# A change to a kernel

A Trainium2 kernel in Tile for eight cores. Each change is traced through the code before it is run; then its result is given, and at the end why.

## The inputs

From the reference program:

~~~python
kernel_name = 'mk_seq_postln_d1_jaxref_r8_28d2cb'
~~~

The reference program's inputs, by name, type and shape, before any split over the cores:

~~~text
L0_attn_x: bfloat16 [4, 1024, 128]
L0_attn_W_Q: bfloat16 [128, 128]
L0_attn_W_K: bfloat16 [128, 128]
L0_attn_W_V: bfloat16 [128, 128]
L0_attn_W_O: bfloat16 [128, 128]
L0_ffn_Wg: bfloat16 [128, 8]
L0_ffn_bg: bfloat16 [8]
L0_ffn_W1: bfloat16 [8, 128, 512]
L0_ffn_b1: bfloat16 [8, 512]
L0_ffn_W2: bfloat16 [8, 512, 128]
L0_ffn_b2: bfloat16 [8, 128]
~~~

## The kernel

This version passes the check below.

~~~python
import numpy as np
from contextlib import ExitStack
from concourse import bass, mybir
from concourse.masks import make_identity
BF = mybir.dt.bfloat16
F32 = mybir.dt.float32
A = mybir.AluOpType
F = mybir.ActivationFunctionType
AX = mybir.AxisListType
B, S, D, H, DK, E, HID = 4, 1024, 128, 16, 8, 8, 512
NQ = 512
NP = 3
SC = 1.0 / float(np.sqrt(8.0))
def input_shard_spec():
    return {"L0_attn_x": (("core_a", "core_b"), None, None)}
def _bf16(a):
    import ml_dtypes
    return np.ascontiguousarray(a.astype(np.float32)).astype(ml_dtypes.bfloat16)
def _tables():
    theta = 1.0 / 10000.0 ** (np.arange(0, DK, 2, dtype=np.float32) / DK)
    ang = np.arange(S, dtype=np.float32)[None, :] * theta.astype(np.float32)[:, None]
    cos, sin = np.cos(ang), np.sin(ang)
    cos8 = np.concatenate([cos, cos], 0)
    sin8 = np.concatenate([-sin, sin], 0)
    ktab = np.tile(np.concatenate([cos8, cos8, sin8, sin8], 0), (4, 1))
    qfull = np.tile(np.concatenate([cos8, sin8, cos8, sin8], 0), (4, 1))
    per = np.zeros((2, 128, NQ + 64), np.float32)
    rowid = np.zeros((2, 128, 4), np.float32)
    for p in range(2):
        q = np.arange(NQ)
        rows = 2 * q + p
        per[p, :, :256] = qfull[:, rows[:256]]
        per[p, :, 256:320] = rows[None, :64] >= np.arange(128)[:, None]
        per[p, :, 320:] = qfull[:, rows[256:]]
        rowid[p] = rows.reshape(4, 128).T
    return _bf16(ktab), _bf16(per), rowid
class K:
    pass
def kernel(tc, ins, outs):
    nc = tc.nc
    x = ins["L0_attn_x"]
    out = outs[0]
    ktab_np, per_np, rowid_np = _tables()
    ktab_d = nc.inline_tensor(ktab_np, name="ktab")
    per_d = nc.inline_tensor(per_np, name="pertab")
    rowid_d = nc.inline_tensor(rowid_np, name="rowidtab")
    st = ExitStack()
    with st:
        cp = st.enter_context(tc.sbuf_pool(name="const", bufs=1))
        wp = st.enter_context(tc.sbuf_pool(name="work", bufs=3))
        pa = st.enter_context(tc.psum_pool(name="pacc", bufs=2))
        pp = st.enter_context(tc.psum_pool(name="ps", bufs=3))
        cache = {}
        def acc_tile(shape, dt, name):
            return pa.tile(shape, dt, name=name, tag="acc")
        def ct(shape, dt, name):
            if name not in cache:
                cache[name] = cp.tile(shape, dt, name=name)
            return cache[name]
        ET = mybir.EngineType
        pro = ExitStack()
        pro.enter_context(tc.manual_schedule(engines={ET.PE, ET.DVE, ET.Activation, ET.Pool, ET.SP}))
        ident = cp.tile([128, 128], BF, name="ident")
        make_identity(nc, ident[:])
        zt = cp.tile([128, 2], BF, name="zt")
        nc.vector.memset(zt[:], 0.0)
        zp = acc_tile([2, 2], F32, "zp")
        nc.tensor.matmul(zp[:], lhsT=zt[:], rhs=zt[:], start=True, stop=True)
        par_pe = nc.tensor.partition_id() % 2
        nc.tensor.matmul(zp[:], lhsT=zt[:], rhs=zt[:], start=True, stop=True)
        wqk = cp.tile([128, 2, D], BF, name="wqk")
        xT = cp.tile([128, S], BF, name="xT")
        ktab = cp.tile([128, S], BF, name="ktabs")
        per = cp.tile([128, NQ + 64], BF, name="per")
        wvT = cp.tile([128, 128], BF, name="wvT")
        woT = cp.tile([128, 128], BF, name="woT")
        nc.scalar.dma_start(wqk[:, 0, :], ins["L0_attn_W_Q"][:, :])
        nc.scalar.dma_start(wqk[:, 1, :], ins["L0_attn_W_K"][:, :])
        xk = cp.tile([128, 8, D], BF, name="xk")
        xkv = x[0].rearrange("(t s) d -> s t d", s=128)
        nc.sync.dma_start(xk[:, 0:4, :], xkv[:, 0:4, :])
        pid = nc.sync.partition_id()
        par = pid % 2
        nc.sync.dma_start(per[:, 0:320], per_d[bass.ds(par, 1), :, 0:320].rearrange("o a b -> (o a) b"))
        nc.scalar.dma_start(ktab[:, 0:512], ktab_d[:, 0:512])
        wv = cp.tile([128, D], BF, name="wv")
        nc.sync.dma_start(wv[:], ins["L0_attn_W_V"][:, :])
        nc.sync.dma_start(xk[:, 4:8, :], xkv[:, 4:8, :])
        nc.sync.dma_start(ktab[:, 512:1024], ktab_d[:, 512:1024])
        nc.sync.dma_start(per[:, 320:576], per_d[bass.ds(par, 1), :, 320:576].rearrange("o a b -> (o a) b"))
        wo = cp.tile([128, D], BF, name="wo")
        nc.sync.dma_start(wo[:], ins["L0_attn_W_O"][:, :])
        xq = cp.tile([128, 2, 2, D], BF, name="xq")
        xv = x[0].rearrange("(c k p) d -> p k c d", c=4, p=2)
        nc.sync.dma_start(xq[:].rearrange("k h m d -> k (h m) d"), xv[bass.ds(par, 1)].rearrange("o k h f -> (o k) h f"))
        rowid = cp.tile([128, 4], F32, name="rowid")
        nc.sync.dma_start(rowid[:], rowid_d[bass.ds(par, 1)].rearrange("o a b -> (o a) b"))
        wg = cp.tile([128, E], BF, name="wg")
        nc.sync.dma_start(wg[:], ins["L0_ffn_Wg"][:, :])
        wgr0 = cp.tile([128, E], BF, name="wgr0")
        nc.sync.dma_start(wgr0[:], ins["L0_ffn_Wg"][0:1, :].rearrange("a b -> (a b)").partition_broadcast(128))
        b2 = cp.tile([E, D], BF, name="b2")
        nc.sync.dma_start(b2[:], ins["L0_ffn_b2"][:, :])
        w1 = cp.tile([128, E, HID], BF, name="w1")
        nc.sync.dma_start(w1[:], ins["L0_ffn_W1"][:, :, :].rearrange("e f h -> f e h"))
        w1r0 = cp.tile([128, E, HID], BF, name="w1r0")
        nc.sync.dma_start(w1r0[:], ins["L0_ffn_W1"][:, 0, :].partition_broadcast(128))
        w2 = cp.tile([128, E, 4, D], BF, name="w2")
        nc.sync.dma_start(w2[:], ins["L0_ffn_W2"][:, :, :].rearrange("e (c h) f -> h e c f", h=128))
        pq = cp.tile([128, H, 2, 2, 8], BF, name="pq")
        pk = cp.tile([128, H, 2, 2, 8], BF, name="pk")
        idv = ident[:].rearrange("d (h e) -> d h e", e=8)
        def build_perm(eng, a, b):
            for r in range(2):
                eng.tensor_copy(pq[:, a:b, r, 0, :], idv[:, a:b])
                eng.tensor_copy(pq[:, a:b, r, 1, 0:4], idv[:, a:b, 4:8])
                eng.tensor_copy(pq[:, a:b, r, 1, 4:8], idv[:, a:b, 0:4])
            for r in range(2):
                eng.tensor_copy(pk[:, a:b, 0, r, :], idv[:, a:b])
                eng.tensor_copy(pk[:, a:b, 1, r, 0:4], idv[:, a:b, 4:8])
                eng.tensor_copy(pk[:, a:b, 1, r, 4:8], idv[:, a:b, 0:4])
        build_perm(nc.gpsimd, 8, 16)
        va = cp.tile([128, 8, H, 32], BF, name="va")
        nc.gpsimd.memset(va[:, 0:4], 1.0)
        nc.gpsimd.memset(va[:, 4:8], 1.0)
        onec = cp.tile([128, 1], BF, name="onec")
        nc.gpsimd.memset(onec[:], 1.0)
        epsc = cp.tile([128, 1], F32, name="epsc")
        nc.gpsimd.memset(epsc[:], 1e-5)
        mhalf = cp.tile([128, 2], F32, name="mhalf")
        nc.gpsimd.memset(mhalf[:], -0.5)
        iot = cp.tile([128, 2, E], F32, name="iot")
        nc.gpsimd.iota(iot[:], pattern=[[0, 2], [1, E]], base=0, channel_multiplier=0, allow_small_or_imprecise_dtypes=True)
        mask = per[:, 256:320]
        x1h, x1l = [], []
        for part in range(2):
            th = cp.tile([128, 2, 128], BF, name=f"x1h{part}")
            nc.gpsimd.memset(th[:, :, 0:1], 1.0)
            tl = cp.tile([128, 2, 128], BF, name=f"x1l{part}")
            nc.gpsimd.memset(tl[:, :, 0:1], 0.0)
            x1h.append(th)
            x1l.append(tl)
        wgd = cp.tile([128, E], F32, name="wgd")
        wgh = cp.tile([128, E], BF, name="wgh")
        wgl = cp.tile([128, E], BF, name="wgl")
        nc.gpsimd.tensor_tensor(wgd[:], wg[:], wgr0[:], op=A.subtract)
        nc.gpsimd.tensor_copy(wgh[:], wgd[:])
        nc.gpsimd.tensor_tensor(wgl[:], wgd[:], wgh[:], op=A.subtract)
        nc.gpsimd.dma_start(wgh[0:1], ins["L0_ffn_bg"][:][None, :])
        wqp0 = cp.tile([128, 2, 128], BF, name="wqp0")
        wqpr = cp.tile([128, 2, 384], BF, name="wqpr")
        q2 = cp.tile([128, 4, NQ], BF, name="q2")
        k2 = cp.tile([128, 4, S], BF, name="k2")
        xTq = xT[:].rearrange("d (k p) -> d k p", p=2)
        def pad_mm(ps, a, b):
            for i, pm in enumerate((pq, pk)):
                nc.tensor.matmul(ps[:, i, 0:32 * (b - a)], lhsT=wqk[:, i, :], rhs=pm[:, a:b].rearrange("d h a b e -> d (h a b e)"), start=True, stop=True)
        def pad_g(g):
            w_ = acc_tile([128, 2, 128], F32, f"wps{g}")
            pad_mm(w_, 4 * g, 4 * g + 4)
            nc.vector.tensor_copy(wqpr[:, :, (g - 1) * 128:g * 128], w_[:])
        def xtrans(h):
            ps = acc_tile([128, 4, 128], BF, "xT_ps")
            for t in range(4):
                nc.tensor.transpose(ps[:, t, :], xk[:, 4 * h + t, :], ident[:])
            nc.vector.tensor_copy(xT[:, h * 512:(h + 1) * 512], ps[:].rearrange("d t s -> d (t s)"))
        def wtrans(dst, src, copy):
            ps = acc_tile([128, 128], BF, "wt_ps")
            nc.tensor.transpose(ps[:], src[:], ident[:])
            copy(dst[:], ps[:])
        def wpad(i, g):
            return wqp0[:, i, :] if g == 0 else wqpr[:, i, (g - 1) * 128:g * 128]
        def project_big(g, h):
            ps = pp.tile([128, 2, 512], F32, name="pj", tag="sc", offset=0)
            nc.tensor.matmul(ps[:, 0, 0:256].rearrange("p (k o) -> p k o", o=1), lhsT=wpad(0, g),
                             rhs=xTq[:, 256 * h:256 * h + 256, bass.ds(par_pe, 1)],
                             start=True, stop=True)
            nc.tensor.matmul(ps[:, 1, :], lhsT=wpad(1, g), rhs=xT[:, h * 512:(h + 1) * 512], start=True, stop=True)
            nc.vector.tensor_tensor(q2[:, g, h * 256:(h + 1) * 256], ps[:, 0, 0:256], per[:, h * 320:h * 320 + 256], op=A.mult)
            nc.vector.tensor_tensor(k2[:, g, h * 512:(h + 1) * 512], ps[:, 1, :], ktab[:, h * 512:(h + 1) * 512], op=A.mult)
        def project_k(g, h):
            pk_ = acc_tile([128, 512], F32, "pjk")
            nc.tensor.matmul(pk_[:], lhsT=wpad(1, g), rhs=xT[:, h * 512:(h + 1) * 512], start=True, stop=True)
            nc.vector.tensor_tensor(k2[:, g, h * 512:(h + 1) * 512], pk_[:], ktab[:, h * 512:(h + 1) * 512], op=A.mult)
        def project_q(gs, h):
            n = len(gs)
            pq_ = acc_tile([128, n, 256], F32, "pjq")
            for i, g in enumerate(gs):
                nc.tensor.matmul(pq_[:, i, :].rearrange("p (k o) -> p k o", o=1), lhsT=wpad(0, g),
                                 rhs=xTq[:, 256 * h:256 * h + 256, bass.ds(par_pe, 1)],
                                 start=True, stop=True)
            nc.vector.tensor_tensor(q2[:, gs[0]:gs[0] + n, h * 256:(h + 1) * 256], pq_[:],
                                    per[:, h * 320:h * 320 + 256].unsqueeze(1).broadcast_to([128, n, 256]), op=A.mult)
        def vproj(h, copy):
            ps = acc_tile([128, 4, 128], F32, "pv")
            for t in range(4):
                tt = 4 * h + t
                nc.tensor.matmul(ps[:, t, :], lhsT=xT[:, tt * 128:(tt + 1) * 128], rhs=wvT[:], start=True, stop=True)
            copy(va[:, 4 * h:4 * h + 4, :, 0:8], ps[:].rearrange("s t (h e) -> s t h e", e=8))
        o = cp.tile([128, 4, 128], BF, name="o")
        rz = cp.tile([128, 2, 2, H], F32, name="rz")
        class Acc:
            def __init__(self, part, gp):
                self.t = None
                self.part = part
                self.gp = gp
                self.first = [True] * 4
            def pv(self, rhs, t, g, j, q0, n):
                if self.t is None:
                    self.t = acc_tile([128, 2, 256], F32, f"acc{self.part}{self.gp}")
                nc.tensor.matmul(self.t[32 * j:32 * j + 32, g - 2 * self.gp, q0:q0 + n], lhsT=va[:, t, 4 * g + j, :], rhs=rhs,
                                 start=self.first[j], stop=True, skip_group_check=True)
                self.first[j] = False
            def normalize(self):
                part, gp = self.part, self.gp
                ob = wp.tile([128, 2, 256], BF, name="ob", bufs=2)
                nc.vector.tensor_copy(ob[:], self.t[:])
                yield
                tp_ = acc_tile([128, 2, 2, 4, 32], BF, "ob_ps")
                for c in range(2):
                    for gg in range(2):
                        nc.tensor.transpose(tp_[:, c, gg].rearrange("q j e -> q (j e)"), ob[:, gg, c * 128:(c + 1) * 128], ident[:])
                yield
                rv = rz[:, part, :, 8 * gp:8 * gp + 8]
                tv = tp_[:].rearrange("q c g j e -> q c (g j) e")
                nc.vector.reciprocal(rv, tv[:, :, :, 8])
                nc.vector.tensor_tensor(o[:, 2 * part:2 * part + 2, 64 * gp:64 * gp + 64].rearrange("p c (j e) -> p c j e", e=8),
                                        tv[:, :, :, 0:8], rv.unsqueeze(3).broadcast_to([128, 2, 8, 8]), op=A.mult)
        ahead = []
        def take():
            if not ahead:
                ahead.append([pp.tile([128, 2, 512], F32, name="sc", tag="sc", offset=0) for _ in range(2)])
            return ahead.pop()
        def warm(n):
            if not ahead:
                ahead.append([pp.tile([128, 2, 512], F32, name="sc", tag="sc", offset=0) for _ in range(2)])
            while n > 0:
                nc.tensor.matmul(ahead[0][0][:, 0, 0:min(n, 512)], lhsT=ident[:], rhs=xT[:, 0:min(n, 512)], start=True, stop=True)
                n -= 512
        def pair(acc, g, pieces, masked):
            base = 256 * acc.part
            sc = take()
            for (t, co, qo, n) in pieces:
                for j in range(4):
                    nc.tensor.matmul(sc[j // 2][:, j % 2, co:co + n],
                                     lhsT=k2[32 * j:32 * j + 32, g, t * 128:(t + 1) * 128],
                                     rhs=q2[32 * j:32 * j + 32, g, qo:qo + n],
                                     start=True, stop=True)
            pts, ms = [], []
            for jp in range(2):
                pt = wp.tile([128, 2, 512], BF, name="pt", bufs=10)
                nc.scalar.activation(pt[:], sc[jp][:], F.Exp, scale=SC)
                def msk(pt=pt):
                    v = pt[:].rearrange("p j (a b) -> p j a b", b=128)[:, :, 0:4:3, 0:64]
                    mv = mask.rearrange("p (a b c) -> p a b c", a=1, b=1).broadcast_to([128, 2, 2, 64])
                    (nc.gpsimd if acc.part or g == 1 else nc.vector).tensor_tensor(v, v, mv, op=A.mult)
                pts.append(pt)
                if masked:
                    ms.append(msk)
            def fin():
                for (t, co, qo, n) in pieces:
                    for j in range(4):
                        acc.pv(pts[j // 2][:, j % 2, co:co + n], t, g, j, qo - base, n)
            return ms, fin
        def odd_pair(acc, gp):
            part = acc.part
            sc = take()
            for gg in range(2):
                for i in range(2):
                    t = 4 * part + 2 * i + 1
                    for j in range(4):
                        nc.tensor.matmul(sc[j // 2][:, j % 2, gg * 128 + 64 * i:gg * 128 + 64 * i + 64],
                                         lhsT=k2[32 * j:32 * j + 32, 2 * gp + gg, t * 128:(t + 1) * 128],
                                         rhs=q2[32 * j:32 * j + 32, 2 * gp + gg, 64 * t:64 * t + 64],
                                         start=True, stop=True)
            pts, ms = [], []
            for jp in range(2):
                pt = wp.tile([128, 2, 4, 64], BF, name="pto", bufs=4)
                nc.scalar.activation(pt[:], sc[jp][:, :, 0:256].rearrange("p j (i c) -> p j i c", i=4), F.Exp, scale=SC)
                def msk(pt=pt):
                    mv = mask.rearrange("p (a b c) -> p a b c", a=1, b=1).broadcast_to([128, 2, 4, 64])
                    (nc.gpsimd if part or gp == 0 else nc.vector).tensor_tensor(pt[:], pt[:], mv, op=A.mult)
                pts.append(pt)
                ms.append(msk)
            def fin():
                for gg in range(2):
                    for i in range(2):
                        t = 4 * part + 2 * i + 1
                        for j in range(4):
                            acc.pv(pts[j // 2][:, j % 2, 2 * gg + i, :], t, 2 * gp + gg, j, 64 * t - 256 * part, 64)
            return ms, fin
        UA = [(0, 0, 0, 256), (1, 256, 128, 128), (2, 384, 128, 128)]
        UB = [[(0, 0, 256, 256), (1, 256, 256, 256)],
              [(2, 0, 256, 256), (3, 256, 256, 256)],
              [(4, 0, 256, 256), (5, 256, 384, 128), (6, 384, 384, 128)]]
        pvs_ = []
        def step(res):
            ms, f = res
            pvs_.append((ms, f))
        def drain(n):
            while len(pvs_) > n:
                ms, f = pvs_.pop(0)
                f()
        def emit_masks(hold=0):
            for ms, _ in pvs_[:len(pvs_) - hold]:
                while ms:
                    ms.pop(0)()
        def run(gen, n=99):
            for _ in range(n):
                if next(gen, StopIteration) is StopIteration:
                    break
        accs = {(p, gp): Acc(p, gp) for p in range(2) for gp in range(2)}
        def prep_w1(a, b):
            for e in range(a, b):
                nc.gpsimd.tensor_tensor(w1[:, e], w1[:, e], w1r0[:, e], op=A.subtract)
            if b == E:
                nc.gpsimd.dma_start(w1[0:1], ins["L0_ffn_b1"][:, :][None, :, :])
        def big_mm(g, h):
            ps = pp.tile([128, 2, 512], F32, name="pj", tag="sc", offset=0)
            nc.tensor.matmul(ps[:, 0, 0:256].rearrange("p (k o) -> p k o", o=1), lhsT=wpad(0, g),
                             rhs=xTq[:, 256 * h:256 * h + 256, bass.ds(par_pe, 1)],
                             start=True, stop=True)
            nc.tensor.matmul(ps[:, 1, :], lhsT=wpad(1, g), rhs=xT[:, h * 512:(h + 1) * 512], start=True, stop=True)
            return ps
        def big_mul(ps, g, h):
            nc.vector.tensor_tensor(q2[:, g, h * 256:(h + 1) * 256], ps[:, 0, 0:256], per[:, h * 320:h * 320 + 256], op=A.mult)
            nc.vector.tensor_tensor(k2[:, g, h * 512:(h + 1) * 512], ps[:, 1, :], ktab[:, h * 512:(h + 1) * 512], op=A.mult)
        build_perm(nc.vector, 0, 8)
        xtrans(0)
        w0 = acc_tile([128, 2, 128], F32, "wps0")
        pad_mm(w0, 0, 4)
        nc.scalar.copy(wqp0[:], w0[:])
        w1_ = acc_tile([128, 2, 128], F32, "wps1")
        pad_mm(w1_, 4, 8)
        nc.scalar.copy(wqpr[:, :, 0:128], w1_[:])
        pjq0 = pp.tile([128, 2, 512], F32, name="pjq0", tag="sc", offset=0)
        nc.tensor.matmul(pjq0[:, 0, 0:256].rearrange("p (k o) -> p k o", o=1), lhsT=wpad(0, 0),
                         rhs=xTq[:, 0:256, bass.ds(par_pe, 1)], start=True, stop=True)
        pjk0 = pp.tile([128, 2, 512], F32, name="pjk0", tag="sc", offset=0)
        nc.tensor.matmul(pjk0[:, 0, :], lhsT=wpad(1, 0), rhs=xT[:, 0:512], start=True, stop=True)
        nc.vector.tensor_tensor(q2[:, 0, 0:256], pjq0[:, 0, 0:256], per[:, 0:256], op=A.mult)
        for a_ in (0, 256):
            nc.vector.tensor_tensor(k2[:, 0, a_:a_ + 256], pjk0[:, 0, a_:a_ + 256], ktab[:, a_:a_ + 256], op=A.mult)
        pj1 = big_mm(1, 0)
        step(pair(accs[0, 0], 0, UA, True))
        big_mul(pj1, 1, 0)
        pad_g(2)
        emit_masks()
        step(pair(accs[0, 0], 1, UA, True))
        project_q([2], 0)
        project_k(2, 0)
        pad_g(3)
        emit_masks()
        pro.close()
        attm = ExitStack()
        st.enter_context(tc.manual_schedule(engines={ET.Activation}))
        st.enter_context(tc.manual_schedule(engines={ET.PE}))
        attv = ExitStack()
        attv.enter_context(tc.manual_schedule(engines={ET.Pool, ET.DVE}))
        steps = [("odd", 0, 0), (0, 2, 0), (0, 3, 0), ("odd", 0, 1),
                 (1, 0, 0), (1, 0, 1), (1, 1, 0), (1, 1, 1), (1, 0, 2), (1, 1, 2), ("odd", 1, 0),
                 (1, 2, 0), (1, 2, 1), (1, 2, 2), (1, 3, 2), ("odd", 1, 1), (1, 3, 0), (1, 3, 1)]
        def do_step(i):
            a, g, u = steps[i - 2]
            if a == "odd":
                step(odd_pair(accs[g, u], u))
            elif a == 0:
                step(pair(accs[0, g // 2], g, UA, True))
            else:
                step(pair(accs[1, g // 2], g, UB[u], u == 2))
            emit_masks(1)
        T = [K(), K()]
        T[0].eng, T[1].eng = nc.gpsimd, nc.gpsimd
        def lnstats(src, nm, ms=(0, 1)):
            stt = ct([128, 2, 6], F32, f"st{nm}")
            mv = ct([128, 2, 2], F32, f"mv{nm}")
            rs = ct([128, 2], F32, f"rs{nm}")
            a, b = ms[0], ms[-1] + 1
            for m in ms:
                nc.vector.bn_stats(stt[:, m, :], src[:, m, :])
            for m in ms:
                nc.vector.bn_aggr(mv[:, m, :], stt[:, m, :])
            nc.vector.tensor_scalar(rs[:, a:b], mv[:, a:b, 1], 1e-5, None, op0=A.add)
            nc.gpsimd.tensor_tensor(rs[:, a:b], rs[:, a:b], mhalf[:, a:b], op=A.pow)
            return mv, rs
        def post(part):
            k = T[part]
            n = str(part)
            k.ac = ct([128, 2, 128], F32, "ac" + n)
            k.live = set()
            oT_ps = acc_tile([128, 2, 128], BF, "oT_ps")
            for c in range(2):
                nc.tensor.transpose(oT_ps[:, c, :], o[:, 2 * part + c, :], ident[:])
            oT = ct([128, 256], BF, "oT" + n)
            nc.vector.tensor_copy(oT[:], oT_ps[:].rearrange("p c q -> p (c q)"))
            yield
            oTv = oT[:].rearrange("e (m k) -> e m k", m=2)
            y_ps = acc_tile([128, 2, 128], F32, "y_ps")
            for m in range(2):
                nc.tensor.matmul(y_ps[:, m, :], lhsT=oTv[:, m, :], rhs=woT[:], start=True, stop=True)
            xr = ct([128, 2, 128], F32, "xr" + n)
            nc.vector.tensor_tensor(xr[:], y_ps[:], xq[:, part], op=A.add)
            mv, rs = lnstats(xr, "a" + n)
            yield
            xh, xl = x1h[part], x1l[part]
            for m in range(2):
                nc.vector.tensor_scalar(xh[:, m, 1:128], xr[:, m, 1:128], mv[:, m, 0:1], rs[:, m:m + 1], op0=A.subtract, op1=A.mult)
            yield
            xT_ps = acc_tile([128, 1, 2, 128], BF, "xlT_ps")
            k.xf = ct([128, 2, 2, 128], BF, "xf" + n)
            for m in range(2):
                nc.tensor.transpose(xT_ps[:, 0, m, :], xh[:, m, :], ident[:])
            nc.vector.tensor_copy(k.xf[:, 0], xT_ps[:, 0])
            yield
            k.x1 = ct([128, 2, 128], F32, "x1" + n)
            for m in range(2):
                k.eng.tensor_scalar(k.x1[:, m, :], xr[:, m, :], mv[:, m, 0:1], rs[:, m:m + 1], op0=A.subtract, op1=A.mult)
            k.eng.tensor_tensor(xl[:, :, 1:128], k.x1[:, :, 1:128], xh[:, :, 1:128], op=A.subtract)
            yield
            xL_ps = acc_tile([128, 2, 128], BF, "xL_ps")
            for m in range(2):
                nc.tensor.transpose(xL_ps[:, m, :], xl[:, m, :], ident[:])
            nc.vector.tensor_copy(k.xf[:, 1], xL_ps[:])
            yield
            lg_ps = acc_tile([128, 2, E], F32, "lg_ps")
            for m in range(2):
                nc.tensor.matmul(lg_ps[:, m, :], lhsT=k.xf[:, 0, m, :], rhs=wgh[:], start=True, stop=False)
                nc.tensor.matmul(lg_ps[:, m, :], lhsT=k.xf[:, 0, m, :], rhs=wgl[:], start=False, stop=False)
                nc.tensor.matmul(lg_ps[:, m, :], lhsT=k.xf[:, 1, m, :], rhs=wgh[:], start=False, stop=True)
            lg = ct([128, 2, E], F32, "lg" + n)
            nc.vector.tensor_copy(lg[:], lg_ps[:])
            mx = ct([128, 2, 8], F32, "mx" + n)
            ix = ct([128, 2, 8], mybir.dt.uint32, "ix" + n)
            for m in range(2):
                nc.vector.max(mx[:, m, :], lg[:, m, :])
            ex = ct([128, 2, E], F32, "exl" + n)
            th = ct([128, 2, E], F32, "th" + n)
            nc.vector.tensor_tensor(ex[:], lg[:], mx[:, :, 0:1].broadcast_to([128, 2, E]), op=A.subtract)
            yield
            nc.scalar.activation(th[:], ex[:], F.Tanh, scale=0.5)
            for m in range(2):
                nc.vector.max_index(ix[:, m, :], mx[:, m, :], lg[:, m, :])
            ixf = ct([128, 2, 2], F32, "ixf" + n)
            nc.vector.tensor_copy(ixf[:], ix[:, :, 0:2])
            m0 = ct([128, 2, E], F32, "m0" + n)
            m1 = ct([128, 2, E], F32, "m1" + n)
            nc.vector.tensor_tensor(m0[:], iot[:], ixf[:, :, 0:1].broadcast_to([128, 2, E]), op=A.is_equal)
            nc.vector.tensor_tensor(m1[:], iot[:], ixf[:, :, 1:2].broadcast_to([128, 2, E]), op=A.is_equal)
            nc.vector.tensor_tensor(m0[:], m0[:], m1[:], op=A.add)
            nc.vector.tensor_scalar(m1[:], m0[:], 1e-8, None, op0=A.add)
            yield
            nc.vector.tensor_scalar(ex[:], th[:], -1.0, 1.0, op0=A.mult, op1=A.add)
            nc.vector.reciprocal(ex[:], ex[:])
            nc.vector.scalar_tensor_tensor(ex[:], th[:], 1.0, ex[:], op0=A.add, op1=A.mult)
            nc.vector.tensor_tensor(m1[:], m1[:], ex[:], op=A.mult)
            den = ct([128, 2], F32, "den" + n)
            nc.vector.tensor_reduce(den[:], m1[:], op=A.add, axis=AX.X)
            nc.vector.tensor_tensor(m0[:], m0[:], ex[:], op=A.mult)
            nc.vector.reciprocal(den[:], den[:])
            k.sel = ct([128, 2, E], F32, "sel" + n)
            nc.vector.tensor_tensor(k.sel[:], m0[:], den[:].unsqueeze(2).broadcast_to([128, 2, E]), op=A.mult)
            selb = ct([128, 2, E], BF, "selb" + n)
            nc.vector.tensor_copy(selb[:], k.sel[:])
            yield
            sT_ps = acc_tile([E, 2, 128], BF, "sT_ps")
            for m in range(2):
                nc.tensor.transpose(sT_ps[:, m, :], selb[:, m, :], ident[:])
            sT = ct([E, 2, 128], BF, "sT" + n)
            nc.vector.tensor_copy(sT[:], sT_ps[:])
            yield
            bb_ps = acc_tile([128, 2, 128], F32, "bb_ps")
            for m in range(2):
                nc.tensor.matmul(bb_ps[:, m, :], lhsT=sT[:, m, :], rhs=b2[:], start=True, stop=True)
            nc.vector.tensor_tensor(k.ac[:], bb_ps[:], (k.ac if k.live else k.x1)[:], op=A.add)
            k.live = {0, 1}
        hsA = cp.tile([128, NP, 4, 256], F32, name="hsA")
        half = [0]
        def w1_half():
            e, b = divmod(half[0], 2)
            half[0] += 1
            w = e + 1
            ps = acc_tile([128, 2, 256], F32, "hh")
            xf2 = T[0].xf[:, 0].rearrange("f m k -> f (m k)")
            for c in range(2):
                nc.tensor.matmul(ps[:, c, :], lhsT=w1[:, w, (2 * b + c) * 128:(2 * b + c + 1) * 128], rhs=xf2, start=True, stop=True)
            nc.vector.tensor_copy(hsA[:, e, 2 * b:2 * b + 2, :], ps[:])
        post0 = post(0)
        n00 = accs[0, 0].normalize()
        n01 = accs[0, 1].normalize()
        n10 = accs[1, 0].normalize()
        p0 = lambda n=1: run(post0, n)
        wt_o = lambda: wtrans(woT, wo, nc.vector.tensor_copy)
        pre = {
            5: [lambda: run(n00)],
            8: [lambda: run(n01)],
            9: [p0],
            10: [p0],
            11: [lambda: project_k(2, 1)],
            13: [w1_half],
            14: [w1_half],
            15: [lambda: run(n10)],
            16: [w1_half],
            17: [w1_half],
            18: [p0, w1_half],
            19: [p0, w1_half],
        }
        keep = {4: 2, 5: 3, 6: 3}
        hooks = {
            2: [lambda: project_q([3], 0), lambda: project_k(3, 0)],
            3: [lambda: wtrans(wvT, wv, nc.vector.tensor_copy), lambda: vproj(0, nc.vector.tensor_copy), lambda: xtrans(1)],
            5: [wt_o],
            4: [lambda: run(n00, 1), lambda: project_q([0, 1], 1)],
            6: [lambda: project_q([2, 3], 1), lambda: warm(256)],
            7: [lambda: run(n01, 1), lambda: project_k(0, 1), lambda: warm(512)],
            8: [lambda: vproj(1, nc.vector.tensor_copy), lambda: warm(512)],
            9: [lambda: project_k(1, 1), lambda: warm(256)],
            10: [lambda: project_k(3, 1), lambda: warm(384)],
            11: [p0, lambda: warm(512)],
            12: [p0, lambda: warm(256)],
            13: [lambda: warm(512)],
            14: [lambda: run(n10, 1), p0, lambda: warm(512)],
            15: [lambda: warm(768)],
            16: [lambda: warm(256)],
            17: [lambda: warm(256)],
            18: [lambda: warm(128)],
        }
        for i in range(2, 20):
            do_step(i)
            for f in pre.get(i, ()):
                f()
            if i >= 4:
                drain(keep.get(i, 2))
            for f in hooks.get(i, ()):
                f()
            if 5 <= i < 9:
                prep_w1(2 * i - 10, 2 * i - 8)
        ov = out[:, :, :].rearrange("b (h m k p) d -> h m k b (p d)", h=2, m=2, p=2)
        def wsl(w, e, c):
            if isinstance(e, int):
                return w[:, e, c, :] if w is w2 else w[:, e, c]
            v = w[:, bass.ds(e, 1)]
            return v[:, 0, c, :] if w is w2 else v[:, 0, c]
        class Hps:
            def __init__(self):
                self.t = pp.tile([128, 2, 512], F32, name="hps", tag="hps", offset=4096, bufs=2)
            def __getitem__(self, k):
                v = self.t[:].rearrange("p b (c q) -> p (b c) q", q=256)
                return v if k == slice(None) else v[k]
        def new_hps():
            return Hps()
        def w1_mm(part, e, ps=None):
            xf2 = T[part].xf[:, 0].rearrange("f m k -> f (m k)")
            if ps is None:
                ps = new_hps()
            for c in range(4):
                nc.tensor.matmul(ps[:, c, :], lhsT=wsl(w1, e, slice(c * 128, (c + 1) * 128)), rhs=xf2, start=True, stop=True)
            return ps
        def gelu_half(ps, hT, m):
            nc.scalar.activation(hT[:, :, m * 128:(m + 1) * 128], ps[:, :, m * 128:(m + 1) * 128] if not isinstance(ps, Hps) else ps[:][:, :, m * 128:(m + 1) * 128], F.Gelu_apprx_tanh)
        def gelu(ps, hT=None):
            if hT is None:
                hT = wp.tile([128, 4, 256], BF, name="hT", bufs=8)
            nc.scalar.activation(hT[:], ps[:], F.Gelu_apprx_tanh)
            return hT
        def w2_pe(part, e, hT, ms=(0, 1), yo=None):
            if yo is None:
                k = (8 * part + e) % 4
                yo = yoT[:, 2 * k:2 * k + 2, :]
            for m in ms:
                for c in range(4):
                    nc.tensor.matmul(yo[:, m, 0:128], lhsT=hT[:, c, m * 128:(m + 1) * 128], rhs=wsl(w2, e, c), start=(c == 0), stop=(c == 3))
            return yo
        def w2_acc(part, e, yo, ms=(0, 1)):
            k = T[part]
            for m in ms:
                nc.vector.scalar_tensor_tensor(k.ac[:, m, :], yo[:, m, 0:128], (k.sel[:, m, e:e + 1] if isinstance(e, int) else k.sel[:, m, bass.ds(e, 1)]),
                                               (k.ac if m in k.live else k.x1)[:, m, :], op0=A.mult, op1=A.add)
                k.live.add(m)
        def w2_mm(part, e, hT, ms=(0, 1)):
            w2_acc(part, e, w2_pe(part, e, hT, ms), ms)
        evs = {}
        for part in range(2):
            for m in range(2):
                evs[part, m] = cp.tile([128, 8, 128], BF, name=f"ev{part}{m}")
        fin = [cp.tile([128, 2, 128], BF, name=f"fin{p}") for p in range(2)]
        def stats0():
            return lnstats(T[0].ac, "b0")
        def final0(mv, rs):
            for m in range(2):
                nc.gpsimd.tensor_scalar(fin[0][:, m, :], T[0].ac[:, m, :], mv[:, m, 0:1], rs[:, m:m + 1], op0=A.subtract, op1=A.mult)
        def final1(yo):
            src = T[1].ac
            stt = ct([128, 2, 6], F32, "stf")
            mv = ct([128, 2, 2], F32, "mvf")
            sd = ct([128, 2], F32, "sdf")
            for m in range(2):
                w2_acc(1, 7, yo[m], (m,))
            for m in range(2):
                nc.vector.bn_stats(stt[:, m, :], src[:, m, :])
            for m in range(2):
                nc.vector.bn_aggr(mv[:, m, :], stt[:, m, :])
                nc.scalar.activation(sd[:, m:m + 1], mv[:, m, 1:2], F.Sqrt, bias=epsc[:])
            for m in range(2):
                nc.vector.reciprocal(sd[:, m:m + 1], sd[:, m:m + 1])
                nc.vector.tensor_scalar(fin[1][:, m, :], src[:, m, :], mv[:, m, 0:1], sd[:, m:m + 1], op0=A.subtract, op1=A.mult)
        def send(part, fin):
            e0, e1 = evs[part, 0], evs[part, 1]
            with tc.collective(replica_groups=[list(range(8))], shared_outs=[e0[:], e1[:]], sems=2) as cc:
                for m, ev in enumerate((e0, e1)):
                    cc.remote_dma_broadcast_einops(ev[:], fin[:, m, :], remote_sem=cc.sems[m], repeat="R p f -> S p R f")
                for m, ev in enumerate((e0, e1)):
                    cc.wait_inc(cc.sems[m], 16, acquire=[ev[:]])
            for m, ev in enumerate((e0, e1)):
                nc.sync.dma_start(ov[part, m], ev[:].rearrange("k (b p) d -> k b (p d)", p=2))
        def slow_attention():
            kid = hsA[:, 0].rearrange("p c q -> p (c q)")
            nc.gpsimd.iota(kid[:], pattern=[[1, S]], base=0, channel_multiplier=0, allow_small_or_imprecise_dtypes=True)
            k2x = ct([32, H, S], BF, "k2x")
            q2x = ct([32, H, NQ], BF, "q2x")
            k2v = k2x[:].rearrange("r (g j) s -> r g j s", j=4)
            q2v = q2x[:].rearrange("r (g j) s -> r g j s", j=4)
            for j in range(4):
                nc.sync.dma_start(k2v[:, :, j, :], k2[32 * j:32 * j + 32, :, :])
                nc.sync.dma_start(q2v[:, :, j, :], q2[32 * j:32 * j + 32, :, :])
            mb = hsA[:, 1].rearrange("p c q -> p (c q)")
            ssb = hsA[:, 2].rearrange("p c q -> p (c q)")
            pb = ct([128, S], BF, "pb")
            ptb = ct([128, 8, 128], BF, "ptb")
            vh = ct([128, 8, 9], BF, "vh")
            nm = ct([128, 1], F32, "nm")
            rr = ct([128, 1], F32, "rr")
            with tc.For_i(0, H, 1) as h:
                nc.vector.tensor_copy(vh[:], va[:, :, bass.ds(h, 1), 0:9].rearrange("p t o e -> p t (o e)"))
                with tc.For_i(0, 4, 1) as c:
                    nc.vector.tensor_scalar(mb[:], kid[:], rowid[:, bass.ds(c, 1)], -3.0e38, op0=A.is_gt, op1=A.mult)
                    for k0 in range(0, S, 512):
                        sps = acc_tile([128, 512], F32, "s_ps")
                        nc.tensor.matmul(sps[:], lhsT=q2x[:, bass.ds(h, 1), bass.ds(c * 128, 128)].rearrange("r o q -> r (o q)"),
                                         rhs=k2x[:, bass.ds(h, 1), k0:k0 + 512].rearrange("r o q -> r (o q)"), start=True, stop=True)
                        nc.vector.tensor_tensor(ssb[:, k0:k0 + 512], sps[:], mb[:, k0:k0 + 512], op=A.add)
                    nc.vector.tensor_reduce(nm[:], ssb[:], op=A.max, axis=AX.X)
                    nc.vector.tensor_scalar(nm[:], nm[:], -SC, None, op0=A.mult)
                    nc.scalar.activation(pb[:], ssb[:], F.Exp, bias=nm[:], scale=SC)
                    tps = acc_tile([128, 8, 128], BF, "t_ps")
                    for t in range(8):
                        nc.tensor.transpose(tps[:, t, :], pb[:, t * 128:(t + 1) * 128], ident[:])
                    nc.vector.tensor_copy(ptb[:], tps[:])
                    pvs = acc_tile([128, 9], F32, "pv_ps")
                    for t in range(8):
                        nc.tensor.matmul(pvs[:], lhsT=ptb[:, t, :], rhs=vh[:, t, :], start=(t == 0), stop=(t == 7))
                    nc.vector.reciprocal(rr[:], pvs[:, 8:9])
                    nc.vector.tensor_scalar(o[:, bass.ds(c, 1), bass.ds(8 * h, 8)].rearrange("p o e -> p (o e)"), pvs[:, 0:8], rr[:], None, op0=A.mult)
        flag = cp.tile([1, 1], mybir.dt.int32, name="flag")
        def check_flag():
            rzf = rz[:].rearrange("p a c h -> p (a c h)")
            ok1 = cp.tile([128, 64], BF, name="ok1")
            ok2 = cp.tile([128, 64], BF, name="ok2")
            nc.vector.tensor_scalar(ok1[:], rzf, 1e-30, None, op0=A.is_ge)
            nc.vector.scalar_tensor_tensor(ok2[:], rzf, 1e20, ok1[:], op0=A.is_le, op1=A.mult)
            yield
            cps = acc_tile([1, 64], F32, "cnt_ps")
            nc.tensor.matmul(cps[:], lhsT=onec[:], rhs=ok2[:], start=True, stop=True)
            cf = cp.tile([1, 1], F32, name="cntf")
            nc.vector.tensor_reduce(cf[:], cps[:], op=A.add, axis=AX.X)
            nc.vector.tensor_copy(flag[:], cf[:])
        hp, hT = {}, {}
        order = [(p, e) for p in range(2) for e in range(E)]
        done = [0]
        def ensure_w1(i):
            if i < 16 and order[i] not in hp:
                hp[order[i]] = w1_mm(*order[i])
        def w2_to(n):
            while done[0] < min(n, 16):
                k = order[done[0]]
                w2_mm(k[0], k[1], hT[k])
                done[0] += 1
        def fast(gen, n=99):
            with tc.high_priority():
                run(gen, n)
        for e in range(NP):
            hp[0, e + 1] = hsA[:, e]
        n11 = accs[1, 1].normalize()
        emit_masks()
        drain(1)
        run(post0, 1)
        ensure_w1(4)
        drain(0)
        yoT = pp.tile([128, 8, 128], F32, name="yo", tag="yo", offset=0, bufs=1)
        y0 = [yoT[:, 4 * h:4 * h + 4, :].rearrange("p (c a) d -> p c (a d)", c=2) for h in range(2)]
        for h in range(2):
            for c in range(2):
                nc.tensor.matmul(y0[h][:, c, :], lhsT=wsl(w1, 0, slice((2 * h + c) * 128, (2 * h + c + 1) * 128)),
                                 rhs=T[0].xf[:, 0].rearrange("f m k -> f (m k)"), start=True, stop=True)
        run(n11, 1)
        attv.close()
        st.enter_context(tc.manual_schedule(engines={ET.DVE}))
        run(post0, 1)
        hT[0, 0] = wp.tile([128, 4, 256], BF, name="hT", bufs=8)
        for h in range(2):
            nc.scalar.activation(hT[0, 0][:, 2 * h:2 * h + 2, :], y0[h], F.Gelu_apprx_tanh)
        ensure_w1(5)
        chk = check_flag()
        post1 = post(1)
        run(n11)
        nc.tensor.matmul(yoT[:, 4:8, :].rearrange("p m d -> p (m d)"), lhsT=ident[:], rhs=xT[:, 0:512], start=True, stop=True)
        NG, ND, NA = 4, 3, 2
        yos = []
        p1 = lambda: run(post1, 1)
        p0 = lambda: run(post0, 1)
        def w2x(i):
            k = order[i]
            yos.append(w2_pe(k[0], k[1], hT[k]))
        def accx(i):
            k = order[i]
            w2_acc(k[0], k[1], yos[i])
        def gx(i):
            hT[order[i]] = gelu(hp[order[i]])
        gx(1)
        p1()
        w2x(0)
        run(chk, 1)
        p0()
        gx(2)
        p1()
        w2x(1)
        p0()
        accx(0)
        accx(1)
        gx(3)
        w2x(2)
        gx(4)
        w2x(3)
        p1()
        ensure_w1(6)
        accx(2)
        p1()
        p1()
        gx(5)
        w2x(4)
        ensure_w1(7)
        accx(3)
        run(chk)
        gx(6)
        w2x(5)
        ensure_w1(8)
        accx(4)
        gx(7)
        p1()
        w2x(6)
        with tc.high_priority():
            _, (count,) = nc.values_load_multi_w_load_instructions(flag[:], engines=[ET.PE, ET.DVE, ET.Activation, ET.Pool, ET.SP], min_val=0, max_val=8192, bass_reorder=False)
        ensure_w1(9)
        accx(5)
        p1()
        gx(8)
        w2x(7)
        ensure_w1(10)
        accx(6)
        gx(9)
        p1()
        w2x(8)
        ensure_w1(11)
        accx(7)
        ln0 = stats0()
        tc.mark_branch_hint_location("guard", hint="LikelyTaken")
        gx(10)
        p1()
        w2x(9)
        ensure_w1(12)
        p1()
        gx(11)
        w2x(10)
        p1()
        accx(8)
        accx(9)
        with tc.If(count < 8192, label="guard"):
            slow_attention()
            run(post(0))
            run(post(1))
            scratch = new_hps()
            hx = wp.tile([128, 4, 256], BF, name="hT", bufs=8)
            with tc.For_i(0, E, 1) as e:
                w1_mm(0, e, scratch)
                gelu(scratch, hx)
                w2_acc(0, e, w2_pe(0, e, hx, yo=yos[8]))
            stats0()
            for e in range(NG):
                w1_mm(1, e, scratch)
                gelu(scratch, hx if e < ND else hT[1, e])
                if e < ND:
                    w2_pe(1, e, hx, yo=yos[8 + e])
                if e < NA:
                    w2_acc(1, e, yos[8 + e])
            w1_mm(1, NG, hp[1, NG])
        ensure_w1(13)
        final0(*ln0)
        send(0, fin[0])
        gx(12)
        w2x(11)
        accx(10)
        gx(13)
        ensure_w1(14)
        w2x(12)
        accx(11)
        gx(14)
        ensure_w1(15)
        w2x(13)
        accx(12)
        w2x(14)
        accx(13)
        accx(14)
        hT[1, 7] = wp.tile([128, 4, 256], BF, name="hT", bufs=8)
        for m in range(2):
            gelu_half(hp[1, 7], hT[1, 7], m)
        final1([w2_pe(1, 7, hT[1, 7], (m,)) for m in range(2)])
        send(1, fin[1])
~~~

## The check

Each version is built for the chip and then run in the instruction-level simulator with its race detector on. The run must end, and the outputs must be finite and agree with the reference within bounds. A version can fail by a data race, a semaphore race, a deadlock, NaN or inf, wrong values, a read of memory that it has not written, or a refusal by the build. The simulator fills memory that was never written with NaN and refuses most reads of bytes that still belong to an earlier tile. Tile gives a tile its slot at its first write; tiles of one tag take their slots in the order in which the code first writes them, while other ready work may be reordered; a deadlock over slots is found when the kernel is built. The race detector takes semaphore waits and drains, with what follows from them, as order. Queue order serves between TensorE's matmuls and transposes, except in the row-tile case below; on another engine it does not order a compute instruction's write after an earlier compute instruction's read, whatever the distance. It also counts as data races, when nothing orders them, two engines on one PSUM bank and 32-partition quadrant, reads included; two matmuls from different row tiles of one tiling mode into one bank and quadrant; and two Pool instructions in which different Q7 cores both read or both write the same 16 partitions, the cores being counted from each operand's start partition. A wait on an engine's compute instruction covers its earlier compute instructions. Most reads of SBUF or PSUM bytes last written under another tensor's name are refused, padding included.

## Change 1, to the kernel above

~~~diff
--- before.py
+++ after.py
@@ -456,6 +456,7 @@
             den = ct([128, 2], F32, "den" + n)
             nc.vector.tensor_reduce(den[:], m1[:], op=A.add, axis=AX.X)
             nc.vector.tensor_tensor(m0[:], m0[:], ex[:], op=A.mult)
+            yield
             nc.vector.reciprocal(den[:], den[:])
             k.sel = ct([128, 2, E], F32, "sel" + n)
             nc.vector.tensor_tensor(k.sel[:], m0[:], den[:].unsqueeze(2).broadcast_to([128, 2, E]), op=A.mult)
@@ -563,9 +564,6 @@
             nc.scalar.activation(hT[:], ps[:], F.Gelu_apprx_tanh)
             return hT
         def w2_pe(part, e, hT, ms=(0, 1), yo=None):
-            if yo is None:
-                k = (8 * part + e) % 4
-                yo = yoT[:, 2 * k:2 * k + 2, :]
             for m in ms:
                 for c in range(4):
                     nc.tensor.matmul(yo[:, m, 0:128], lhsT=hT[:, c, m * 128:(m + 1) * 128], rhs=wsl(w2, e, c), start=(c == 0), stop=(c == 3))
@@ -685,15 +683,17 @@
         run(post0, 1)
         ensure_w1(4)
         drain(0)
-        yoT = pp.tile([128, 8, 128], F32, name="yo", tag="yo", offset=0, bufs=1)
-        y0 = [yoT[:, 4 * h:4 * h + 4, :].rearrange("p (c a) d -> p c (a d)", c=2) for h in range(2)]
+        def yo_tile():
+            return pp.tile([128, 4, 128], F32, name="yo", tag="yo", offset=0, bufs=2)
+        y0 = [yo_tile()[:].rearrange("p (c a) d -> p c (a d)", c=2) for h in range(2)]
         for h in range(2):
             for c in range(2):
                 nc.tensor.matmul(y0[h][:, c, :], lhsT=wsl(w1, 0, slice((2 * h + c) * 128, (2 * h + c + 1) * 128)),
                                  rhs=T[0].xf[:, 0].rearrange("f m k -> f (m k)"), start=True, stop=True)
         run(n11, 1)
         attv.close()
-        st.enter_context(tc.manual_schedule(engines={ET.DVE}))
+        dm = ExitStack()
+        dm.enter_context(tc.manual_schedule(engines={ET.DVE}))
         run(post0, 1)
         hT[0, 0] = wp.tile([128, 4, 256], BF, name="hT", bufs=8)
         for h in range(2):
@@ -702,14 +702,17 @@
         chk = check_flag()
         post1 = post(1)
         run(n11)
-        nc.tensor.matmul(yoT[:, 4:8, :].rearrange("p m d -> p (m d)"), lhsT=ident[:], rhs=xT[:, 0:512], start=True, stop=True)
         NG, ND, NA = 4, 3, 2
-        yos = []
+        yos, banks = [], {}
         p1 = lambda: run(post1, 1)
         p0 = lambda: run(post0, 1)
         def w2x(i):
             k = order[i]
-            yos.append(w2_pe(k[0], k[1], hT[k]))
+            b = i // 2
+            if b not in banks:
+                banks[b] = acc_tile([128, 4, 128], F32, "yoa") if b % 3 == 2 else yo_tile()
+            yos.append(banks[b][:, 2 * (i % 2):2 * (i % 2) + 2, :])
+            w2_pe(k[0], k[1], hT[k], yo=yos[i])
         def accx(i):
             k = order[i]
             w2_acc(k[0], k[1], yos[i])
@@ -723,7 +726,6 @@
         gx(2)
         p1()
         w2x(1)
-        p0()
         accx(0)
         accx(1)
         gx(3)
@@ -731,46 +733,49 @@
         gx(4)
         w2x(3)
         p1()
+        p0()
         ensure_w1(6)
-        accx(2)
         p1()
+        run(chk)
+        dm.close()
         p1()
         gx(5)
+        ensure_w1(7)
+        accx(2)
+        accx(3)
         w2x(4)
-        ensure_w1(7)
-        accx(3)
-        run(chk)
         gx(6)
-        w2x(5)
         ensure_w1(8)
-        accx(4)
+        run(post0)
         gx(7)
         p1()
-        w2x(6)
+        w2x(5)
         with tc.high_priority():
             _, (count,) = nc.values_load_multi_w_load_instructions(flag[:], engines=[ET.PE, ET.DVE, ET.Activation, ET.Pool, ET.SP], min_val=0, max_val=8192, bass_reorder=False)
         ensure_w1(9)
+        fast(post1, 1)
+        accx(4)
         accx(5)
-        p1()
         gx(8)
+        w2x(6)
+        ensure_w1(10)
+        gx(9)
+        fast(post1, 1)
         w2x(7)
-        ensure_w1(10)
+        ensure_w1(11)
         accx(6)
-        gx(9)
-        p1()
-        w2x(8)
-        ensure_w1(11)
         accx(7)
         ln0 = stats0()
         tc.mark_branch_hint_location("guard", hint="LikelyTaken")
         gx(10)
-        p1()
+        fast(post1, 2)
+        w2x(8)
+        ensure_w1(12)
         w2x(9)
-        ensure_w1(12)
-        p1()
         gx(11)
         w2x(10)
         p1()
+        run(post1)
         accx(8)
         accx(9)
         with tc.If(count < 8192, label="guard"):
@@ -798,19 +803,20 @@
         gx(12)
         w2x(11)
         accx(10)
+        accx(11)
         gx(13)
         ensure_w1(14)
         w2x(12)
-        accx(11)
         gx(14)
         ensure_w1(15)
         w2x(13)
         accx(12)
+        accx(13)
         w2x(14)
-        accx(13)
         accx(14)
         hT[1, 7] = wp.tile([128, 4, 256], BF, name="hT", bufs=8)
         for m in range(2):
             gelu_half(hp[1, 7], hT[1, 7], m)
-        final1([w2_pe(1, 7, hT[1, 7], (m,)) for m in range(2)])
+        with tc.manual_schedule(engines={ET.DVE}):
+            final1([w2_pe(1, 7, hT[1, 7], (m,), yo=acc_tile([128, 4, 128], F32, "yoa")) for m in range(2)])
         send(1, fin[1])
~~~

### Trace

1. Hunks in order.
 - `post` gains a `yield` before `nc.vector.reciprocal(den[:], den[:])`, so it now has 12 stages: S9 ends at `m0*ex`, S10 makes `k.sel`, S11 is `sT_ps`, S12 is `bb_ps`.
 - `w2_pe` loses its default `yo`.
 - `yoT` (one 4 KiB tile) becomes `yo_tile()`, 2 KiB, tag "yo", offset 0, bufs 2. `y0` takes two of them.
 - DVE manual order moves to `dm`, which closes early.
 - The dummy matmul into `yoT[:, 4:8]` is removed.
 - `w2x` keeps `banks[i // 2]`; every third bank is an `acc` tile.
 - `p0`, `p1`, `chk`, `accx`, `w2x` calls are reordered, and some become `fast`.
 - The last `accx` calls move, and `final1` runs under a DVE manual context with `acc` tiles.

2. Is post0 still in step with its readers? The loop runs S1 and S2 (pre 9, 10), S3 and S4 (hooks 11, 12), S5 (hook 14), S6 and S7 (pre 18, 19). The tail runs S8, then S9 after `dm` opens, then one `p0()` for S10. `accx(0)` follows, so `k.sel` exists. S11 comes after `w2x(3)`, and S12 at `run(post0)`.

3. `accx(0)` now runs before S12, so `k.ac` has not been written. Does it read unwritten bytes? `(k.ac if m in k.live else k.x1)` picks `k.x1` because `k.live` is empty, then adds m. `accx(1)` reads `k.ac`. S12 uses `(k.ac if k.live else k.x1)`, hence `ac`, and adds the bias. The sum is the same, in another order. `stats0()` follows `accx(7)` and `run(post0)`, so it is complete.

4. post1: S1 before `w2x(0)`, S2 before `w2x(1)`, S3 after `w2x(3)`, S4 before `run(chk)`, S5 after `dm.close()`. S6 comes after `gx(7)`, S7 and S8 by `fast`, S9 and S10 by `fast(post1, 2)`, S11 by `p1()`, S12 by `run(post1)`. `ensure_w1(8)` is order (1,0) and reads `T[1].xf[:, 0]`, written in S4. `accx(8)` needs `T[1].sel` (S10) and finds `live` = {0,1} from S12. Both precede it.

5. "yo" slots. In first-write order: y0[0], y0[1], banks 0, 1, 3, 4, 6, 7 (b % 3 != 2).
 - Banks 0 and 1 wait for the two gelus of `hT[0, 0]`, which `w2x(0)` needs anyway.
 - Bank 3 (`w2x(6)`) needs bank 0 free: `accx(0)`, `accx(1)` are earlier.
 - Bank 4 (`w2x(8)`) needs bank 1 free: `accx(2)`, `accx(3)` are earlier.
 - Bank 6 (`w2x(12)`) needs bank 3 free, by `accx(6)` and `accx(7)`.
 - Bank 7 (`w2x(14)`) needs bank 4 free, last used in the If.

 No wait points forward.

6. Bytes: two slots of 4*128*4 = 2048 B occupy 0..4095, as `yoT` did; "hps" starts at 4096. "sc" slot 0 (0..4095) is now covered by two smaller slots. Its last users are attention scores, read by exps before `y0` in ACT and PE program order. How the pool orders half-overlapping slots of two tags is not printed; offset 0 sharing with "sc" already existed.

7. "acc" has two slots. From `w2x(4)`, bank 2 holds one until `accx(5)`. Between them come `bb_ps` (S12), `xL_ps` (S6) and `lg_ps` (S7). Would a strict rotation hand `xL_ps` the slot of bank 2? Then `xL_ps` would wait for `accx(5)`, which needs `w2x(5)`, behind it on the in-order PE: a deadlock. But the unchanged loop keeps `accs[1, 1].t` from i = 15 to the tail while several `hh`, `xL_ps` and `lg_ps` tiles pass through the same tag, and its release needs later PE work. Rotation would deadlock there too, so the free slot is taken. Each of the three has one DVE reader that does not wait on bank 2.

8. Bank 5 (5 % 3 = 2) is first written by `w2x(10)` and lives over the If to `accx(11)`. `sT_ps` and `bb_ps` of post1 use the other slot in turn. Inside the If, `s_ps`, `t_ps`, `pv_ps` and every tile of `post` are used one at a time: each is evacuated before the next is needed. One slot suffices, also in the loops. After the If, `accx(11)` frees bank 5 before `final1`'s two "yoa" tiles.

9. Slow path. It uses `yos[8]` for part 0, then `yos[8]`, `yos[9]`, `yos[10]` for part 1, and accumulates two. All three exist before the If, since `w2x(10)` precedes it. `accx(10)` then takes `yos[10]`, and `w2x(11)` takes `hT[1, 3]` rewritten in the If. `hp[1, 4]` is refreshed as well. This matches NG, ND, NA = 4, 3, 2.

10. PSUM within a bank. Two experts share one 2 KiB bank, and `start=(c == 0)` clears bits for the whole bank. The Trainium skill's PSUM page says only bits are cleared, not data. Each four-matmul chain closes before the next opens on PE, so no open sum is lost. DVE reading one half against PE writing the other would collide; Tile serializes same-bank accesses of two engines within one tensor, and separate tiles have separate banks.

11. hps and hT. `ensure_w1(6)` follows `gx(4)`, 7 follows `gx(5)`, 8 `gx(6)`, 9 `gx(7)`, 10 `gx(8)`, 11 `gx(9)`, 12 `gx(10)`, 13 `gx(11)`. In the If, `scratch` needs one slot, free after `gx(11)`. hT has eight buffers; `gx(k)` needs only `w2x(k-8)` complete, which always precedes.

12. Does automatic DVE order break anything? Accumulation into `k.ac` is tied by read-after-write on one tile; `flag` is written by `run(chk)` before the load. Pool was already automatic while sharing that load and If. PE and ACT keep program order: the S8 tanh needs `lg_ps`, emitted on PE before `w2x(6)`; no PE work before it needs that tanh.

13. `final1`: `yo[m]` is a "yoa" tile, and `w2_pe` writes `yo[:, m, 0:128]`, the half that `w2_acc` reads. The other half is never read. All `w2_pe` callers pass `yo`. The removed dummy matmul fed no reader.

14. No fault found. The riskiest new access is the `acc` slot that bank 2 and bank 5 hold while post1's tiles pass; the one-at-a-time use, with free-slot assignment shown by `accs[1, 1]`, closes it. The half-size "yo" slots over "sc" are the remaining unknown. The forecast is a pass.

Verdict before the run: it passes the check (chance of passing: 77 in 100).

### Result

The version deadlocked.

~~~text
concourse.bass_interp.DeadlockException: Deadlock detected!
Tile s_ps_1434 (needed by I-1408, BassTileLoopBlock from kernel.py::630) is waiting for a slot of tag 'acc' of pool 'pacc' (bufs=2); only 1 of that tag's slots is held (by yoa_1369), but this control-flow block can't start until as many are free as its body uses.
If the tiles on a line above must be live at the same time, raise bufs= for their tag or give some of them another tag.
Core 0, ins I-1465, InstMatmult from kernel.py::393 deadlocked waiting for instruction I-1463, InstTensorScalarPtr from kernel.py::650 to complete in instruction I-1465
Core 0, ins I-1465, InstMatmult from kernel.py::393 deadlocked waiting for instruction I-1454, InstMatmult from kernel.py::648 to start in instruction I-1465
Core 0, ins I-1465, InstMatmult from kernel.py::393 deadlocked waiting for instruction I-1408, BassTileLoopBlock from kernel.py::630 to start in instruction I-1465
Core 0, ins I-1466, InstMatmult from kernel.py::393 deadlocked waiting for instruction I-1463, InstTensorScalarPtr from kernel.py::650 to complete in instruction I-1466
Core 0, ins I-1466, InstMatmult from kernel.py::393 deadlocked waiting for instruction I-1454, InstMatmult from kernel.py::648 to start in instruction I-1466
Core 0, ins I-1466, InstMatmult from kernel.py::393 deadlocked waiting for instruction I-1465, InstMatmult from kernel.py::393 to start in instruction I-1466
Core 0, ins I-1467, InstTensorCopy from kernel.py::395 deadlocked waiting for instruction I-1465, InstMatmult from kernel.py::393 to complete in instruction I-1467
Core 0, ins I-1467, InstTensorCopy from kernel.py::395 deadlocked waiting for instruction I-1466, InstMatmult from kernel.py::393 to complete in instruction I-1467
Core 0, ins I-1467, InstTensorCopy from kernel.py::395 deadlocked waiting for instruction I-1454, InstMatmult from kernel.py::648 to start in instruction I-1467
Core 0, ins I-1469, InstMatmult from kernel.py::400 deadlocked waiting for instructio
~~~

## Trying a fix

The message says `s_ps_1434`, first written in the loop block I-1408 (line 630), waits for tag 'acc' of 'pacc', bufs=2. `yoa_1369` holds one slot, and the block cannot start until as many are free as its body uses. That body writes `s_ps`, `t_ps` and `pv_ps`, so it likely asks for both. Since `5 % 3 == 2`, the line with `b % 3 == 2` puts bank 5 in "acc": `w2x(10)` writes it before `tc.If`, and `accx(10)`, `accx(11)` release it only afterwards. Step 8's one-slot count is wrong. The list of waits is cut. One repair is to leave no "acc" tile live over the If. Bank 5 can follow bank 3 in "yo", freed by `accx(7)`. Bank 2 is released by `accx(5)` and may stay; `final1`'s tiles come later.

~~~diff
--- before.py
+++ after.py
@@ -711,5 +711,5 @@
             b = i // 2
             if b not in banks:
-                banks[b] = acc_tile([128, 4, 128], F32, "yoa") if b % 3 == 2 else yo_tile()
+                banks[b] = acc_tile([128, 4, 128], F32, "yoa") if b == 2 else yo_tile()
             yos.append(banks[b][:, 2 * (i % 2):2 * (i % 2) + 2, :])
             w2_pe(k[0], k[1], hT[k], yo=yos[i])
~~~

Both "acc" slots are free at the If. In "yo", banks 4 and 5 hold the two slots over it; bank 5 waits for `accx(6)` and `accx(7)`, bank 6 for bank 4's last use, which is in the If, bank 7 for `accx(10)` and `accx(11)`, all emitted earlier. The space stays 4096 bytes, below "hps". A race or refused read at the half-size slots over "sc", or another slot wait in the If, may still be hidden, but a pass is likelier. Chance of passing: 80 in 100.

The patched version passed the check.

The run confirms that with bank 5 in "yo" nothing deadlocks and the outputs agree; the patched version was not run on a chip. The patch cures the fault for the check. It gives up the third buffer after bank 2: `w2x(10)` now waits for `accx(7)`, and `w2x(14)` for `accx(11)`. Bank 7, first written after the `If`, could use "acc" instead; no run tested that.

## Why change 1 failed

For a block whose own tiles hold no slot of the tag yet, the rule comes from the message: a control-flow block starts only when as many slots of a tag are free as its body uses, so a tile outside such a block whose last reader comes after it may keep its slot only if the slots left are enough for the body. Here one of two was held and the other was not enough, so the body needs both. The original kernel kept all these outputs in `yoT`, outside tag `acc`, and the `acc` tiles that it wrote before the `If` had their last readers before it too. The instructions listed as deadlocked stand behind the block: in the part of the list that is printed, they wait for it, for instructions of its body or for one another.

On a chip. The build stops while the instructions are being ordered, so no program exists and nothing reaches a chip.

The trace in hindsight. Step 8 went wrong. It saw that bank 5 "lives over the If to `accx(11)`" and then closed with "One slot suffices, also in the loops." That counted tiles live at one moment, as for straight-line code, and assumed without checking that a loop block takes slots one by one.

The printed code showed the danger: `bufs=2` for `pacc`, three tile names under tag `acc` inside `tc.For_i`, and a holder whose last reader follows the `If`. That should have raised the question of slots reserved at entry.

Step 7's free-slot argument serves the unrolled code but does not carry over to a control-flow block. Step 14 named the right slot, but against post1's tiles and not the loop's, and closed it with that argument. The "yo" over "sc" overlap left open there also stands in the patched version, whose run met no fault from it.

Step 13 has two slips that change nothing. `w2_mm` calls `w2_pe` without `yo`, but only `w2_to` calls `w2_mm`, and nothing calls `w2_to`; and `yo[:, m, 0:128]` is a quarter of the "yoa" tile, not a half.

To carry over. When a change keeps a tile live across an `If` or dynamic loop, count the slots of its tag that the block's body uses, less those that the block's own tiles already hold, as needed all at once at entry, and check that the free ones suffice without any release that comes after the block.
